# A change to a kernel

A Trainium2 kernel in Tile. Each change is traced through the code before it is run; then its result is given, and at the end why.

## The inputs

From the reference program:

~~~python
kernel_name = 'mk_decoder_postln_d2_seqx_r4_93d3ae'
~~~

The reference program's inputs, by name, type and shape:

~~~text
x: float32 [4, 512, 256]
ctx_1024: float32 [4, 512, 256]
mask_BxSxS2_bk1: bool [4, 512, 512]
L0_attn_fwd_in_proj_w: float32 [1024, 256]
L0_attn_fwd_conv_w: float32 [512, 4]
L0_attn_fwd_conv_b: float32 [512]
L0_attn_fwd_x_proj_w: float32 [48, 512]
L0_attn_fwd_dt_proj_w: float32 [512, 16]
L0_attn_fwd_dt_proj_b: float32 [512]
L0_attn_fwd_A_log: float32 [512, 16]
L0_attn_fwd_D: float32 [512]
L0_attn_fwd_out_proj_w: float32 [256, 512]
L0_attn_bwd_in_proj_w: float32 [1024, 256]
L0_attn_bwd_conv_w: float32 [512, 4]
L0_attn_bwd_conv_b: float32 [512]
L0_attn_bwd_x_proj_w: float32 [48, 512]
L0_attn_bwd_dt_proj_w: float32 [512, 16]
L0_attn_bwd_dt_proj_b: float32 [512]
L0_attn_bwd_A_log: float32 [512, 16]
L0_attn_bwd_D: float32 [512]
L0_attn_bwd_out_proj_w: float32 [256, 512]
L0_attn_ln_gamma: float32 [256]
L0_attn_ln_beta: float32 [256]
L0_xattn_w_q: float32 [16, 256, 64]
L0_xattn_w_k: float32 [16, 256, 64]
L0_xattn_w_v: float32 [16, 256, 64]
L0_xattn_w_o: float32 [1024, 256]
L0_xattn_b_o: float32 [256]
L0_xattn_gamma: float32 [256]
L0_xattn_beta: float32 [256]
L0_ffn_shared_up: float32 [1, 256, 1024]
L0_ffn_shared_down: float32 [1, 1024, 256]
L0_ffn_routed_up: float32 [8, 256, 1024]
L0_ffn_routed_down: float32 [8, 1024, 256]
L0_ffn_router_w: float32 [256, 8]
L1_attn_Wq: float32 [256, 256]
L1_attn_bq: float32 [256]
L1_attn_Wk: float32 [256, 256]
L1_attn_bk: float32 [256]
L1_attn_Wv: float32 [256, 256]
L1_attn_bv: float32 [256]
L1_attn_Wo: float32 [256, 256]
L1_attn_bo: float32 [256]
L1_attn_Wq_lsr: float32 [16, 16, 32]
L1_attn_Wk_lsr: float32 [16, 16, 32]
L1_xattn_W_Q: float32 [16, 256, 16]
L1_xattn_W_K: float32 [16, 256, 16]
L1_xattn_W_V: float32 [16, 256, 16]
L1_xattn_g_w: float32 [256, 256]
L1_xattn_g_b: float32 [256]
L1_xattn_out_w: float32 [256, 256]
L1_xattn_out_b: float32 [256]
L1_ffn_t_emb: float32 [4, 256]
L1_ffn_sw1: float32 [256, 512]
L1_ffn_sb1: float32 [512]
L1_ffn_sw3: float32 [256, 512]
L1_ffn_sb3: float32 [512]
L1_ffn_sw2: float32 [512, 256]
L1_ffn_sb2: float32 [256]
L1_ffn_w1: float32 [8, 256, 256]
L1_ffn_b1: float32 [8, 256]
L1_ffn_w2: float32 [8, 256, 256]
L1_ffn_b2: float32 [8, 256]
~~~

## The kernel

This version passes the check below. Parts that the changes do not touch are left out, as marked.

~~~python
from contextlib import ExitStack
import numpy as np
import concourse.bass as bass
import concourse.tile as tile
from concourse import mybir
from concourse._compat import with_exitstack
F32 = mybir.dt.float32
R32 = mybir.dt.float32r
U8 = mybir.dt.uint8
BF = mybir.dt.bfloat16
U32 = mybir.dt.uint32
I32 = mybir.dt.int32
# ... lines 13 to 16 left out
B, S, D = 4, 512, 256
NT = B * S
P = 128
TB = S // P
# ... lines 21 to 23 left out
NE = 8
# ... lines 25 to 52 left out
def layernorm4(nc, k, y, out, name):
    mv = k.small.tile([P, TB, 2], F32, name="ln_mv")
    for i in range(TB):
        st = k.small.tile([P, 6], F32, name="ln_st")
        nc.vector.bn_stats(st, y[:, i, :])
        nc.vector.bn_aggr(mv[:, i, :], st)
    r = rstd_of(nc, k.small, mv[:, :, 1], TB, k.nhalf, EPS, "ln", k)
    for i in range(TB):
        nc.vector.tensor_scalar(out[:, i, :], y[:, i, :], mv[:, i, 0:1], r[:, i : i + 1], ALU.subtract, ALU.mult)
def to_T(nc, k, x, name, pool, psum, tag, bufs=None, psum_bufs={}, tag_=None):
    xT = pool.tile([P, D // P, S], F32, name=name, tag=tag_ or name, bufs=bufs)
    for c in range(D // P):
        ps = psum.tile([P, S], F32, name=name + "_ps", tag=tag, **psum_bufs)
        for i in range(TB):
            nc.tensor.transpose(ps[:, i * P : (i + 1) * P], x[:, i, c * P : (c + 1) * P], k.ident)
        if c % 2:
            nc.scalar.copy(xT[:, c, :], ps)
# ... lines 70 to 89 left out
def mamba_pre(nc, tc, k, a, b, di, m, big, med, ps, dram):
# ... lines 91 to 94 left out
    src = a["xT"] if di == 0 else a["xTr"]
    nc.sync.dma_start(out=m.xT, in_=src[:, b, :].rearrange("(c p) t -> p c t", p=P))
# ... lines 97 to 119 left out
    nc.scalar.copy(dlb, pd)
# ... lines 121 to 127 left out
    nc.scalar.copy(m.C, pt)
# ... lines 129 to 146 left out
def mamba_scan(nc, tc, k, a, di, m, big, med, ps):
# ... lines 148 to 156 left out
    for n in range(NST + 1):
# ... lines 158 to 161 left out
        for c in range(4):
# ... lines 163 to 174 left out
            if len(late) > 1 or n == NST and c == 3:
                add(*late.pop(0))
# ... lines 177 to 223 left out
def softmax_rows(nc, k, sp, n, bias, scale, smp, small, name, z, bufs=3):
    sm = smp.tile([P, 512], F32, name=name + "_sm", bufs=bufs)
    mx = small.tile([P, 1], F32, name=name + "_mx")
    nc.vector.tensor_tensor_reduce(sm[:, 0:n], sp, bias, -scale, 3.0e38, ALU.add, ALU.min, accum_out=mx)
    nc.scalar.activation(sm[:, 0:n], sm[:, 0:n], AF.Exp, bias=mx, scale=-1.0, accum_out=z)
    return sm
# ... lines 230 to 233 left out
def xattn_keys(nc, k, a, kv, wp, med, ps):
    wk, wv = load_w(nc, wp, a["x_wk"], "x_wk"), load_w(nc, wp, a["x_wv"], "x_wv")
    for b in range(B):
        ctxT = med.tile([P, 2, S], F32, name="x_ctxT")
        nc.sync.dma_start(out=ctxT, in_=a["ctxT"][:, b, :].rearrange("(c p) t -> p c t", p=P))
        for c in range(8):
            pk = ps.tile([P, S], F32, name="x_pk", tag="kv")
# ... lines 241 to 243 left out
            nc.scalar.copy(hi, pk)
# ... lines 245 to 247 left out
            for n, t in enumerate((hi, lo)):
                nc.sync.dma_start(out=kv.k[n, b, c], in_=t.bitcast(F32))
        for i in range(TB):
            v = med.tile([P, 2, S], F32, name="x_vw")
            for c in range(2):
                pv = ps.tile([P, S], F32, name="x_pv", tag="kv")
                for kk in range(2):
                    nc.tensor.matmul(pv, lhsT=ctxT[:, kk, i * P : (i + 1) * P], rhs=wv[:, kk, c * S : (c + 1) * S], start=kk == 0, stop=kk == 1)
                nc.scalar.copy(v[:, c, :], pv)
                yield
            nc.sync.dma_start(out=kv.v[b, i], in_=v.rearrange("p c n -> p (c n)"))
def xattn(nc, tc, k, a, b, kv, xin, big, med, ps, xout):
# ... lines 260 to 264 left out
    cnt = k.small.tile([P, TB], F32, name="x_cnt")
# ... lines 266 to 275 left out
    def values(hg):
        v = big.tile([P, TB, D], F32, name="x_v", bufs=2)
        nc.sync.dma_start(out=v, in_=kv.v[b, :, :, hg * D : (hg + 1) * D].rearrange("i p n -> p i n"))
        return v
    def queries(pair, dst):
# ... lines 281 to 285 left out
        nc.scalar.copy(hi, pq)
# ... lines 287 to 298 left out
    def keys(pair):
        st = []
        for e in range(2):
            t = med.tile([P, S], R32, name="x_sk", bufs=4)
            for half in range(2):
                nc.sync.dma_start(out=t.bitcast(F32)[64 * half : 64 * half + 64, :], in_=kv.k[0, b, pair, 64 * e : 64 * e + 64, :])
            st.append(t)
        lo = med.tile([P, S], R32, name="x_kl", bufs=2)
        nc.sync.dma_start(out=lo.bitcast(F32), in_=kv.k[1, b, pair])
# ... lines 308 to 314 left out
    def settle(pair, z, pa, oT):
        h2 = pair % 2
        nc.vector.reciprocal(z, z)
        nc.vector.tensor_tensor(z, z, bc(cnt, 2, 2), ALU.add)
        kv.mark = z[0:1, 0, 0:1]
        zr = med.tile([P, TB, 2, 64], F32, name="x_zr")
        nc.scalar.copy(zr, z.unsqueeze(3).to_broadcast([P, TB, 2, 64]))
        pz = ps.tile([P, S], F32, name="x_pz", tag="xtp", bufs=2)
        for i in range(TB):
            nc.tensor.transpose(pz[:, i * P : (i + 1) * P], zr[:, i, :, :].rearrange("p h d -> p (h d)"), k.ident)
        zT = med.tile([P, S], F32, name="x_zT", tag="x_zr")
        nc.scalar.copy(zT, pz)
        yield
        nc.vector.tensor_tensor(oT[:, h2, :], pa, zT, ALU.mult)
        if h2:
            wo = wt["x_wo"]
            yield
            yield
            for j in range(2):
                po = ps.tile([P, 2, D], F32, name="x_po", tag="xtp", bufs=2)
                for i in range(2):
                    t0 = (2 * j + i) * P
                    for hh in range(2):
                        nc.tensor.matmul(po[:, i, :], lhsT=oT[:, hh, t0 : t0 + P], rhs=wo[:, hh, :], start=hh == 0, stop=hh == 1)
                nc.vector.tensor_tensor(cb[:, 2 * j : 2 * j + 2, :], po, cb[:, 2 * j : 2 * j + 2, :], ALU.add)
                yield
# ... lines 341 to 343 left out
    for pair in range(8):
# ... lines 345 to 352 left out
        pa = ps.tile([P, S], F32, name="x_pa", tag="xpa", bufs=1)
        z = k.small.tile([P, TB, 2], F32, name="x_z")
        ex, pts = {}, {}
        def score(i, e):
            sp = ps.tile([P, S], F32, name="x_sp", tag="xps", bufs=2)
            r = slice(64 * e, 64 * e + 64)
            qs = cur["q"][e][:, i * P : (i + 1) * P]
            nc.tensor.matmul(sp, lhsT=qs, rhs=cur["k"][e], start=True, stop=False)
            nc.tensor.matmul(sp, lhsT=qs[r, :], rhs=cur["kl"][r, :], start=False, stop=True)
            ex[i, e] = softmax_rows(nc, k, sp, S, mb[:, i, :], 0.125, med, k.small, "x", z[:, i, e : e + 1])
        def turn(i, e):
            tp = ps.tile([P, TB, P], F32, name="x_tp", tag="xtp", bufs=2)
            for j in range(TB):
                nc.tensor.transpose(tp[:, j, :], ex[i, e][:, j * P : (j + 1) * P], k.ident)
            pts[i, e] = med.tile([P, TB, P], F32, name="x_pT", bufs=4)
            nc.scalar.copy(pts[i, e], tp)
        def mix(i):
            for j in range(TB):
                for e in range(2):
                    c0 = h2 * P + e * 64
                    nc.tensor.matmul(pa[e * 64 : e * 64 + 64, i * P : (i + 1) * P], lhsT=v[:, j, c0 : c0 + 64], rhs=pts[i, e][:, j, :], start=j == 0, stop=j == TB - 1, tile_position=(0, e * 64), skip_group_check=True)
        for i in range(TB + 2):
            for e in range(2):
                if i < TB:
                    score(i, e)
                if 1 <= i <= TB:
                    turn(i - 1, e)
# ... lines 380 to 388 left out
            if i >= 2:
                mix(i - 2)
        pend = settle(pair, z, pa, oT)
# ... lines 392 to 395 left out
    mv = k.small.tile([P, TB, 2], F32, name="ln_mv")
    for i in range(TB):
        st = k.small.tile([P, 6], F32, name="ln_st")
        nc.vector.bn_stats(st, cb[:, i, :])
        nc.vector.bn_aggr(mv[:, i, :], st)
    sd = k.small.tile([P, TB], F32, name="x_sd")
    nc.gpsimd.tensor_scalar(sd, mv[:, :, 1], float(D) / (D - 1), None, ALU.mult)
    s2 = k.small.tile([P, TB], F32, name="x_s2")
# ... lines 404 to 406 left out
    z = cb if xout is None else xout
# ... lines 408 to 413 left out
    kv.out = z
def route(nc, k, lg, keep, pool, ps):
# ... lines 416 to 448 left out
    end = pool.tile([P, NE], F32, name="rt_end")
    nc.vector.tensor_tensor_scan(end, k.ones[:, 0:NE], nt, 0.0, ALU.mult, ALU.add)
    st = pool.tile([P, NE], F32, name="rt_st")
    nc.vector.tensor_tensor(st, end, nt, ALU.subtract)
# ... lines 453 to 464 left out
    nc.vector.tensor_tensor(te, bc(end, NTILE, 1), bc(k.iota8[:, 0:NTILE], NE, 2), ALU.is_le)
# ... lines 466 to 471 left out
def ffn_start(nc, k, a, m, wp, shp, xs, x2d):
# ... lines 473 to 476 left out
    m.sup = shp.tile([P, 2, 1024], F32, name="f_sup", tag="w0")
    m.sdn = shp.tile([P, 8, D], F32, name="f_sdn", tag="w1")
def ffn_up(nc, a, m, e, mark):
    t, n = ((m.sup, a["f_sup"]), (m.sdn, a["f_sdn"]))[e] if e < 2 else (m.wu[:, e - 2, :, :], a["f_rup"][e - 2])
    nc.gpsimd.tensor_copy(t[0:1, 0, 0:1], mark)
    nc.sync.dma_start(out=t, in_=n.rearrange("(c p) n -> p c n", p=P))
def ffn(nc, tc, k, a, accd, xs, xrt, yrt, m, wp, keep, med, ps):
# ... lines 484 to 493 left out
    for b in range(B):
        xT = to_T(nc, k, xs[b], "f_xT", med, ps, "fpt", bufs=4, tag_="f_hr")
        pg = ps.tile([P, TB, NE], F32, name="f_pg", tag="fpd")
        for i in range(TB):
            for kk in range(2):
                nc.tensor.matmul(pg[:, i, :], lhsT=xT[:, kk, i * P : (i + 1) * P], rhs=wr[:, kk, :], start=kk == 0, stop=kk == 1)
        nc.vector.tensor_copy(lg[:, b * TB : (b + 1) * TB, :], pg)
# ... lines 501 to 519 left out
    sc = []
    for j in range(NTB):
        for s in range(2):
            g = nc.gpsimd.indirect_dma_start(out=xrt, out_offset=bass.IndirectOffsetOnAxis(ap=m.slot[:, s, j : j + 1], axis=0), in_=xs[j // TB][:, j % TB, :], in_offset=None)
            for o in sc:
                tc.declare_no_dep(g.ins, o, reason="slots are distinct")
            sc.append(g.ins)
# ... lines 527 to 553 left out
    def turn(h):
        hT = med.tile([P, 8, P], F32, name="f_hT", bufs=2)
        for f in range(2):
            ph = ps.tile([P, TB, P], F32, name="f_ph", tag="fht", bufs=2)
            for c in range(4):
                nc.tensor.transpose(ph[:, c, :], h[:, f, c * P : (c + 1) * P], k.ident)
            if f:
                nc.scalar.copy(hT[:, 4 * f : 4 * f + 4, :], ph)
            else:
                nc.vector.tensor_copy(hT[:, 4 * f : 4 * f + 4, :], ph)
        return hT
# ... lines 565 to 574 left out
    for j in range(NTILE):
        hT = turn(h)
# ... lines 577 to 584 left out
def ffn_gather(nc, k, m, accd, yrt, xs, pool):
    for b in range(B):
# ... lines 587 to 615 left out
def attn_weights(nc, k, pool, a):
    w = pool.tile([P, 4, 2, D], F32, name="a_w", tag="w0")
    for i, n in enumerate("qkvo"):
        nc.sync.dma_start(out=w[:, i, :, :], in_=a["a_w" + n].rearrange("(c p) n -> p c n", p=P))
        setattr(k, "a_w" + n, w[:, i, :, :])
    r = pool.tile([P, 1540], F32, name="a_r", tag="w1")
    k.lsr = [r[:, 512 * i : 512 * i + 512].rearrange("p (c n) -> p c n", c=4) for i in range(2)]
    k.a_bv, k.a_bo = r[:, 1024:1280], r[:, 1280:1536]
    k.a_bq, k.a_bk = r[:, 1536:1538], r[:, 1538:1540]
    nc.gpsimd.memset(r[:, 0:1024], 0.0)
    for t, n in zip(k.lsr, ("a_lq", "a_lk")):
        for h in range(NH):
            c, i = h // 8 * 2 + h % 2, h % 8 // 2
            nc.sync.dma_start(out=t[(h % 8) * 16 : (h % 8) * 16 + 16, c, i * 32 : i * 32 + 32], in_=a[n][h])
    for t, n in ((k.a_bv, "a_bv"), (k.a_bo, "a_bo")):
        nc.scalar.dma_start(out=t, in_=a[n].partition_broadcast(P))
    for t, n in ((k.a_bq, "a_bq"), (k.a_bk, "a_bk")):
        nc.sync.dma_start(out=t, in_=a[n].rearrange("(c p) -> p c", p=P))
# ... lines 634 to 647 left out
    k.w2 = pool.tile([P, 8, 2, D], F32, name="g_w2")
    nc.sync.dma_start(out=k.w2, in_=a["g_w2"].rearrange("e (c p) n -> p e c n", p=P))
    nc.vector.tensor_scalar(k.w2, k.w2, 0.25, None, ALU.mult)
    k.gb1 = pool.tile([P, 8, 2], F32, name="g_gb1")
    nc.sync.dma_start(out=k.gb1, in_=a["g_b1"].rearrange("e (c p) -> p e c", p=P))
    k.bias2 = pool.tile([P, 8, D], F32, name="g_bias2")
def glu_bias(nc, k, pool, a):
    b2 = pool.tile([P, 8, D], F32, name="g_b2", bufs=1)
    nc.scalar.dma_start(out=b2, in_=a["g_b2"].partition_broadcast(P))
    for r in range(8):
        ea, eb = (3 * r) % 8, (3 * r + 7) % 8
        nc.gpsimd.tensor_tensor(k.bias2[:, r, :], b2[:, ea, :], b2[:, eb, :], ALU.add)
    nc.vector.tensor_scalar(k.g_b2s, k.g_b2s, 2.0, None, ALU.mult)
    nc.gpsimd.tensor_tensor(k.bias2, k.bias2, bc(k.g_b2s, 8, 1), ALU.add)
    nc.vector.tensor_scalar(k.bias2, k.bias2, 0.25, None, ALU.mult)
def fill_vpad(nc, vp, i, src, bias):
    sv = src.rearrange("p (g e d) -> p g e d", g=8, e=2)
    for e in range(2):
        dst = vp[:, i, :, e, e * 16 : e * 16 + 16]
        if bias is None:
            nc.scalar.copy(dst, sv[:, :, e, :])
        else:
            bv = bias.rearrange("p (g e d) -> p g e d", g=8, e=2)
            nc.vector.tensor_tensor(dst, sv[:, :, e, :], bv[:, :, e, :], ALU.add)
def l1_project(nc, tc, k, x, m, med, ps, dram):
    m.xT = to_T(nc, k, x, "a_xT", med, ps, m.tag, bufs=1)
    yield
    m.d = []
    qTs = []
    for wt, bt, nm in ((k.a_wq, k.a_bq, "q"), (k.a_wk, k.a_bk, "k")):
        qT = med.tile([P, 2, S], F32, name="a_T" + nm, bufs=1)
        qTs.append(qT)
        for c in range(2):
            pq = ps.tile([P, S], F32, name="a_pq", tag=m.tag)
            for kk in range(2):
                nc.tensor.matmul(pq, lhsT=wt[:, kk, c * P : (c + 1) * P], rhs=m.xT[:, kk, :], start=kk == 0, stop=kk == 1)
            nc.scalar.activation(qT[:, c, :], pq, AF.Identity, bias=bt[:, c : c + 1])
            yield
        m.d.append(dram.tile([2, NH, 32, S], F32, name="a_d" + nm))
    for c in range(4):
        for side in range(2):
            pq = ps.tile([P, S], F32, name="a_pq", tag=m.tag)
            nc.tensor.matmul(pq, lhsT=k.lsr[side][:, c, :], rhs=qTs[side][:, c // 2, :], start=True, stop=True)
            hi = med.tile([P, S], R32, name="a_hi", bufs=2)
            nc.scalar.copy(hi, pq)
            lo = med.tile([P, S], R32, name="a_lo", bufs=2)
            nc.vector.tensor_tensor(lo, pq, hi.bitcast(F32), ALU.subtract)
            for n, t in enumerate((hi, lo)):
                nc.sync.dma_start(out=m.d[side][n, 4 * c : 4 * c + 4, :, :].rearrange("r p t -> (r p) t"), in_=t.bitcast(F32))
            yield
def l1_stacks(nc, m, c4, big):
    st = []
    for side, parts in enumerate(((0, 1, 0), (0, 0, 1))):
        t = big.tile([96, 4, S], R32, name="a_s" + "qk"[side], bufs=3)
        for n, part in enumerate(parts):
            nc.sync.dma_start(out=t.bitcast(F32)[32 * n : 32 * n + 32, :, :], in_=m.d[side][part, 4 * c4 : 4 * c4 + 4, :, :].rearrange("r p t -> p r t"))
        st.append(t)
    return st
def l1_values(nc, k, m, ps):
    for j in range(2):
        pv = ps.tile([P, 2, D], F32, name="a_pv", tag=m.tag)
        for i in range(2):
            t0 = (2 * j + i) * P
            for kk in range(2):
                nc.tensor.matmul(pv[:, i, :], lhsT=m.xT[:, kk, t0 : t0 + P], rhs=k.a_wv[:, kk, :], start=kk == 0, stop=kk == 1)
            fill_vpad(nc, m.v, 2 * j + i, pv[:, i, :], k.a_bv)
        yield
def l1_out(nc, k, m, x, ps):
    nc.gpsimd.tensor_tensor(x, x, bc(k.a_bo, TB, 1), ALU.add)
    yield
    for j in range(2):
        two = slice(2 * j, 2 * j + 2)
        po = ps.tile([P, 2, D], F32, name="a_po", tag="pre")
        for i in range(2):
            t0 = (2 * j + i) * P
            for c in range(2):
                nc.tensor.matmul(po[:, i, :], lhsT=m.oT[:, c, t0 : t0 + P], rhs=k.a_wo[:, c, :], start=c == 0, stop=c == 1)
        nc.vector.tensor_tensor(x[:, two, :], po, x[:, two, :], ALU.add)
        yield
    layernorm4(nc, k, x, x, "a_ln")
# ... lines 728 to 752 stand in the diff
        else:
            nc.scalar.copy(pts[r][:, o : o + i + 1, :], tp[:, 0 : i + 1, :])
    def mix(m, c4, i):
        e = c4 % 2
        for j in range(i + 1):
            for r in range(4):
                nc.tensor.matmul(m.pa[32 * r : 32 * r + 32, i * P : (i + 1) * P], lhsT=m.v[:, j, c4 // 2 * 4 + r, e, :], rhs=pts[r][:, i * (i + 1) // 2 + j, :], start=e == 0 and i == 0, stop=e == 1 and i == TB - 1 and j == i, tile_position=(0, 32 * r), skip_group_check=True)
    def settle(m, c8):
        zs = k.small.tile([P, TB, 8], F32, name="a_zs", bufs=2)
        nc.vector.reciprocal(zs, m.z[:, :, c8 * 8 : c8 * 8 + 8])
        zr = med.tile([P, TB, 8, 16], F32, name="a_zr", bufs=1)
        nc.gpsimd.tensor_copy(zr, zs.unsqueeze(3).to_broadcast([P, TB, 8, 16]))
        pz = ps.tile([P, S], F32, name="a_pz", tag="pre")
        for i in range(TB):
            nc.tensor.transpose(pz[:, i * P : (i + 1) * P], zr[:, i, :, :].rearrange("p h d -> p (h d)"), k.ident)
# ... lines 768 to 785 stand in the diff
    nc.vector.tensor_tensor(dst[:, two, :], pp, ct[:, two, :], ALU.mult)
    rt = med.tile([P, 2, D], F32, name="r_rt", bufs=2)
    sw = lambda t: t.rearrange("p i (a t) -> p (i a) t", t=2)
    nc.vector.tensor_tensor(sw(rt), sw(pp)[:, :, ::-1], sw(st[:, two, :]), ALU.mult)
    nc.gpsimd.tensor_tensor(dst[:, two, :], dst[:, two, :], rt, ALU.add)
def ret_proj(nc, ps, src, wt, ip):
    pp = ps.tile([P, 2, D], F32, name="r_pp", tag="rp")
    for i in range(2):
        t0 = (2 * ip + i) * P
        for kk in range(2):
            nc.tensor.matmul(pp[:, i, :], lhsT=src[:, kk, t0 : t0 + P], rhs=wt[:, kk, :], start=kk == 0, stop=kk == 1)
    return pp
def ret_ctx(nc, tc, k, a, b, m, big, med, ps):
    ctxT = med.tile([P, 2, S], F32, name="r_ctxT", bufs=1)
    nc.sync.dma_start(out=ctxT, in_=a["ctxT"][:, b, :].rearrange("(c p) t -> p c t", p=P))
    m.vp = k.r_vpad[b % 2]
    v = big.tile([P, TB, D], F32, name="r_v", bufs=1)
    kx = big.tile([P, TB, D], F32, name="r_kx", bufs=1)
    for ip in range(2):
        pv = ret_proj(nc, ps, ctxT, k.r_wv, ip)
        nc.scalar.copy(v[:, 2 * ip : 2 * ip + 2, :], pv)
        for i in range(2):
            fill_vpad(nc, m.vp, 2 * ip + i, pv[:, i, :], None)
        yield
        rotate(nc, k, med, ret_proj(nc, ps, ctxT, k.r_wk, ip), k.cosk, k.sink, ip, kx)
        yield
    m.kE = big.tile([P, 2, 2, S], F32, name="r_kE", bufs=2)
    m.sb = big.tile([P, 2, TB - 1, P], F32, name="r_sb", bufs=2)
    for c in range(2):
        pt = ps.tile([P, S], F32, name="r_pt", tag="rp")
        for i in range(TB):
            nc.tensor.transpose(pt[:, i * P : (i + 1) * P], kx[:, i, c * P : (c + 1) * P], k.ident)
        nc.scalar.activation(m.kE[:, c, 0, :], pt, AF.Copy, scale=k.eo[:, 0:1])
        nc.scalar.activation(m.kE[:, c, 1, :], pt, AF.Copy, scale=k.eo[:, 1:2])
        yield
        pst = ps.tile([P, TB - 1, P], F32, name="r_pst", tag="rp")
        for i in range(TB - 1):
            nc.tensor.matmul(pst[:, i, :], lhsT=kx[:, i, c * P : (c + 1) * P], rhs=v[:, i, c * P : (c + 1) * P], start=True, stop=True)
        nc.vector.tensor_tensor(m.sb[:, c, :, :], pst, bc(k.bdm, TB - 1, 1), ALU.mult)
        for i in range(1, TB - 1):
            nc.gpsimd.tensor_tensor(m.sb[:, c, i, :], m.sb[:, c, i, :], m.sb[:, c, i - 1, :], ALU.add)
        yield
def ret_query(nc, tc, k, x, m, big, med, ps):
    xT = to_T(nc, k, x, "r_xT", med, ps, "rp", bufs=1)
    yield
    qx = big.tile([P, TB, D], F32, name="r_qx", bufs=1)
    m.gate = big.tile([P, TB, D], F32, name="r_gate", bufs=2)
    for ip in range(2):
        rotate(nc, k, med, ret_proj(nc, ps, xT, k.r_wq, ip), k.cosq, k.sinq, ip, qx)
        yield
        pg = ret_proj(nc, ps, xT, k.r_gw, ip)
        gl = med.tile([P, 2, D], F32, name="r_gl", bufs=1)
        nc.vector.tensor_tensor(gl, pg, bc(k.r_gb, 2, 1), ALU.add)
        th = med.tile([P, 2, D], F32, name="r_th", bufs=1)
        nc.scalar.activation(th, gl, AF.Tanh, scale=0.5)
        nc.vector.scalar_tensor_tensor(m.gate[:, 2 * ip : 2 * ip + 2, :], th, 1.0, gl, ALU.add, ALU.mult)
        yield
    m.qT = big.tile([P, 2, S], F32, name="r_qT", bufs=2)
    for c in range(2):
        pt = ps.tile([P, S], F32, name="r_pt", tag="rp")
        for i in range(TB):
            nc.tensor.transpose(pt[:, i * P : (i + 1) * P], qx[:, i, c * P : (c + 1) * P], k.ident)
        nc.scalar.copy(m.qT[:, c, :], pt)
        yield
def ret_norm(nc, k, x, m, ret, ip, med, ps):
    pn = ps.tile([P, 2, D], F32, name="r_pn", tag="rp")
    for i in range(2):
        for c in range(2):
            nc.tensor.transpose(pn[:, i, c * P : (c + 1) * P], ret[:, c, i * P : (i + 1) * P], k.ident)
    g = lambda t: t.rearrange("p i (h d) -> p (i h) d", d=16)
    mu = k.small.tile([P, 2 * NH], F32, name="r_mu", bufs=2)
    nc.vector.tensor_reduce(mu, g(pn), AX.X, ALU.add)
    nc.vector.tensor_scalar(mu, mu, 1.0 / 16, None, ALU.mult)
    xm = med.tile([P, 2, D], F32, name="r_xm", bufs=2)
    nc.vector.tensor_tensor(g(xm), g(pn), bc(mu, 16, 2), ALU.subtract)
    sq = med.tile([P, 2, D], F32, name="r_sq", bufs=1)
    nc.scalar.activation(sq, xm, AF.Square)
    yield
    va = k.small.tile([P, 2 * NH], F32, name="r_va", bufs=2)
    nc.vector.tensor_reduce(va, g(sq), AX.X, ALU.add)
    nc.gpsimd.tensor_scalar(va, va, 4.0 / 16, 4.0 * EPS, ALU.mult, ALU.add)
    rs = k.small.tile([P, 2 * NH], F32, name="r_rs", bufs=2)
# ... lines 868 to 877 left out
    nc.scalar.copy(yT, pt)
# ... lines 879 to 885 left out
def ret_mix(nc, tc, k, x, m, big, med, ps):
    nc.gpsimd.tensor_tensor(x, x, bc(k.r_ob, TB, 1), ALU.add)
    cells = [(ip, c, g) for ip in range(2) for c in range(2) for g in range(4)]
    norms = []
    sm, pr, ret = {}, {}, {}
    for t in range(len(cells) + 1):
        if t < len(cells):
            ip, c, g = cells[t]
            q = slice(32 * g, 32 * g + 32)
            ss = ps.tile([P, 2, 2, P], F32, name="r_ss", tag="ss")
            for i in range(2):
                t0 = (2 * ip + i) * P
                for e in range(2):
                    nc.tensor.matmul(ss[:, i, e, :], lhsT=m.kE[q, c, e, t0 : t0 + P], rhs=m.qT[q, c, t0 : t0 + P], start=True, stop=True, tile_position=(32 * g, 0))
# ... lines 900 to 902 left out
        if t > 0:
            ip, c, g = cells[t - 1]
            if g == 0:
                pr = ps.tile([P, 2 * P], F32, name="r_pr", tag="pr")
                for n, i in enumerate(i for i in (2 * ip, 2 * ip + 1) if i > 0):
                    o = (i % 2) * P
                    nc.tensor.matmul(pr[:, o : o + P], lhsT=m.sb[:, c, i - 1, :], rhs=m.qT[:, c, i * P : (i + 1) * P], start=n == 0, stop=False, skip_group_check=True)
            for e in range(2):
                for i in range(2):
                    nc.tensor.matmul(pr[32 * g : 32 * g + 32, i * P : (i + 1) * P], lhsT=m.vp[:, 2 * ip + i, c * 4 + g, e, :], rhs=sm[t - 1][:, i, e, :], start=False, stop=e == 1 and i == 1, tile_position=(0, 32 * g), skip_group_check=True)
            if g == 3:
                if c == 0:
                    ret = med.tile([P, 2, 2 * P], F32, name="r_ret", bufs=2)
                nc.scalar.copy(ret[:, c, :], pr)
# ... lines 917 to 925 left out
def l1_ffn(nc, tc, k, b2, xTb, big, med, ps, out):
    N2 = 2 * S
    hs = big.tile([P, 4, N2], F32, name="g_hs", bufs=1)
    for bb in range(2):
        sl = slice(bb * S, bb * S + S)
        for c in range(4):
            p1 = ps.tile([P, S], F32, name="g_p1", tag="aps")
            p3 = ps.tile([P, S], F32, name="g_p3", tag="aps")
            for pp, wt in ((p1, k.g_s1), (p3, k.g_s3)):
                for kk in range(2):
                    nc.tensor.matmul(pp, lhsT=wt[:, kk, c * P : (c + 1) * P], rhs=xTb[:, kk, sl], start=kk == 0, stop=kk == 1)
            ah = med.tile([P, S], F32, name="g_ah")
            nc.scalar.activation(ah, p1, AF.Identity, scale=0.5, bias=k.g_b1h[:, c : c + 1])
            th = med.tile([P, S], F32, name="g_th")
            nc.scalar.activation(th, ah, AF.Tanh)
            nc.vector.scalar_tensor_tensor(ah, th, 1.0, ah, ALU.add, ALU.mult)
            nc.vector.scalar_tensor_tensor(hs[:, c, sl], p3, k.g_b3s[:, c : c + 1], ah, ALU.add, ALU.mult)
    outv = out.rearrange("(g i r) d -> g r i d", g=2, r=8)
    for r in range(8):
        xr = [xTb[:, kk, r::8] for kk in range(2)]
        hr = []
        for e in ((3 * r) % 8, (3 * r + 7) % 8):
            pe = ps.tile([P, 2, P], F32, name="g_pe", tag="aps")
            hh = med.tile([P, 2, P], F32, name="g_hh", bufs=4)
            for f in range(2):
                for kk in range(2):
                    nc.tensor.matmul(pe[:, f, :], lhsT=k.w1[:, e, kk, f * P : (f + 1) * P], rhs=xr[kk], start=kk == 0, stop=kk == 1)
                nc.scalar.activation(hh[:, f, :], pe[:, f, :], AF.Gelu, bias=k.gb1[:, e, f : f + 1])
            hr.append((e, hh))
        py = ps.tile([P, D], F32, name="g_py", tag="aps")
        for c in range(4):
            nc.tensor.matmul(py, lhsT=hs[:, c, r::8], rhs=k.g_s2[:, c, :], start=c == 0, stop=False)
        for kk in range(2):
            nc.tensor.matmul(py[:, kk * P : (kk + 1) * P], lhsT=xr[kk], rhs=k.ident, start=False, stop=False)
        for n, (e, hh) in enumerate(hr):
            for f in range(2):
                nc.tensor.matmul(py, lhsT=hh[:, f, :], rhs=k.w2[:, e, f, :], start=False, stop=n == 1 and f == 1)
        y = med.tile([P, D], F32, name="g_y")
        nc.vector.tensor_tensor(y, py, k.bias2[:, r, :], ALU.add)
        st = k.small.tile([P, 6], F32, name="g_st")
        nc.vector.bn_stats(st, y)
        mv = k.small.tile([P, 2], F32, name="g_mv")
        nc.vector.bn_aggr(mv, st)
        rs = rstd_of(nc, k.small, mv[:, 1:2], 1, k.nhalf, EPS, "g", k)
        nc.vector.tensor_scalar(y, y, mv[:, 0:1], rs, ALU.subtract, ALU.mult)
        nc.sync.dma_start(out=outv[b2, r], in_=y)
@with_exitstack
def body(ctx, tc, a, stage=6, src=None, frm=0):
    nc = tc.nc
    k = K()
    const = ctx.enter_context(tc.tile_pool(name="const", bufs=1))
    for n in ("ident", "rev"):
        t = const.tile([P, P], F32, name="c_" + n)
        nc.sync.dma_start(out=t, in_=a["c_" + n])
        setattr(k, n, t)
    k.nhalf = const.tile([P, 2 * NH], F32, name="nhalf")
    nc.gpsimd.memset(k.nhalf, -0.5)
    k.phalf = const.tile([P, NH], F32, name="phalf")
    nc.gpsimd.memset(k.phalf, 0.5)
    k.ln_g = load_row(nc, const, a["ln_g"], D, "ln_g")
    k.ln_b = load_row(nc, const, a["ln_b"], D, "ln_b")
    dram1 = ctx.enter_context(tc.tile_pool(name="dram1", bufs=1, space=bass.MemoryType.DRAM))
    x2d = dram1.tile([NT, D], F32, name="x2d")
    rows = lambda t, b: t[b * S : (b + 1) * S, :].rearrange("(i p) d -> p i d", p=P)
    outf = a["out"].rearrange("b s d -> (b s) d")
    def drive(g, n):
        for _ in range(n):
            if next(g, False) is False:
                return
    def opener(stack, prefix):
        def pool(name, bufs=1, **kw):
            if kw.get("space") != bass.MemoryType.DRAM:
                kw["reuse_waits"] = "tile"
            return stack.enter_context(tc.tile_pool(name=prefix + name, bufs=bufs, **kw))
        return pool
    end = lambda: iter(())
    def finish(xs):
        for b in range(B):
            nc.sync.dma_start(out=rows(outf, b), in_=xs[b])
    cu, ca = ExitStack(), ExitStack()
    with ExitStack() as c1:
        pool = lambda name, bufs, **kw: c1.enter_context(tc.tile_pool(name=name, bufs=bufs, **kw))
        k.small = pool("small0", 8)
# ... lines 1009 to 1014 stand in the diff
        mstack = ExitStack()
        mpool = opener(mstack, "m")
        right = dict(side="right")
        mwp, mbig, mmed = mpool("w", **right), mpool("big", **right), mpool("med", **right)
        mps = mpool("ps", space=PSUM, **right)
        kstack = ExitStack()
        kpool = opener(kstack, "k")
        kg = xattn_keys(nc, k, a, kv, kpool("w"), kpool("med", 2), kpool("ps", 3, space=PSUM))
        x1, ms = {}, {}
        def pre(it):
            ms[it] = K()
            return mamba_pre(nc, tc, k, a, it // 2, it % 2, ms[it], mbig, mmed, mps, dram)
        def attend(b):
            yield from xattn(nc, tc, k, a, b, kv, x1[b], x.big, x.med, x.ps, xa[b] if b == B - 1 and stage > 2 else None)
            x2 = kv.out
            if b < B - 1 or stage <= 2:
                nc.gpsimd.dma_start(out=rows(outf if stage == 2 else x2d, b), in_=x2)
            yield
        if src is None:
            g0 = pre(0)
            next(g0)
            mamba_weights(nc, tc, k, mwp, a)
            drive(g0, 99)
        else:
            x2d = src
        xs_, out = [], end()
        def step(n):
            while n and xs_:
                if next(xs_[0], False) is False:
                    xs_.pop(0)
                else:
                    n -= 1
        last = 2 * B - 1
        def close(it):
            yield from mamba_out(nc, tc, k, a, it % 2, ms[it], mmed, mps)
            if it % 2:
                b = it // 2
                x1[b] = x.med.tile([P, TB, D], F32, name="x1", bufs=2)
                mamba_post(nc, tc, k, a, b, ms[it - 1].yo, ms[it].yo, mmed, mps, x1[b])
                if stage == 1:
                    nc.sync.dma_start(out=rows(outf, b), in_=x1[b])
                else:
                    xs_.append(attend(b))
            yield
        x = K()
        for it in range(2 * B if src is None else 0):
            nx = pre(it + 1) if it < last else end()
            for n, c in mamba_scan(nc, tc, k, a, it % 2, ms[it], mbig, mmed, mps):
                if c == 0:
                    drive(out, 1)
                if c == 2 and n >= 4:
                    drive(nx, 1)
                if it < 2:
                    drive(kg, 1 if c % 2 else 0)
                elif c != 1:
                    step(1)
            if it == 1:
                drive(kg, 999)
                kstack.close()
                xpool = opener(c1, "x")
                x.big, x.med = xpool("big"), xpool("med")
                x.ps = xpool("ps", space=PSUM)
# ... lines 1077 to 1082 stand in the diff
        small = opener(ctx, "l")("small", 4, side="right")
        shp = opener(ca, "a")("w", side="right")
        fm = K()
# ... lines 1086 to 1092 stand in the diff
            step(1)
            if e < NE + 2 and kv.mark is not old:
                for _ in range(2 if e else 3):
                    if e < NE + 2:
                        ffn_up(nc, a, fm, e, kv.mark)
                        e += 1
                old = kv.mark
    if stage <= 2:
        cu.close()
        return
    if frm >= 3:
        for b in range(B):
            nc.sync.dma_start(out=xa[b], in_=rows(src, b))
    def shared_psum(pool, bufs):
        ps = pool("ps", space=PSUM)
        p = K()
        p.tile = lambda s, d, name, tag: ps.tile(s, d, name=name, tag=tag, bufs=bufs[tag])
        return p
    k.small = small
    xrt = dram1.tile([NTILE * P, D], F32, name="xrt")
    yrt = dram1.tile([NTILE * P, D], F32, name="yrt")
    accd = dram1.tile([NT, D], F32, name="accd")
    keep = opener(ctx, "f")("keep")
    gg = end()
    with ExitStack() as cf:
        if frm < 3:
# ... lines 1119 to 1125 stand in the diff
    ret_weights(nc, k, rpool("w"), a)
    with ExitStack() as c:
        pool = opener(c, "a")
        big, med, adram = pool("big"), pool("med"), pool("dram", 2, space=bass.MemoryType.DRAM)
        psa = shared_psum(pool, {"pre": 2, "asp": 3, "atp": 2, "apa": 1})
        if frm < 3:
            gg = ffn_gather(nc, k, fm, accd, yrt, xa, med)
        if stage == 3:
            drive(gg, 99)
        vpad = make_vpad(nc, pool("v"), "a_vpad", 2)
        st, ms = {}, [K() for _ in range(B)]
        for b in range(B):
            ms[b].v, ms[b].tag = vpad[b % 2], "pre" if b else "asp"
        def project(b):
            if b < B:
                yield from l1_project(nc, tc, k, xa[b], ms[b], med, psa, adram)
                yield from l1_values(nc, k, ms[b], psa)
        def stacks(g):
            if g < 4 * B:
                st[g] = l1_stacks(nc, ms[g // 4], g % 4, big)
        set_consts(nc, k, big, a, (("cmask", S),))
        if frm < 4 and stage > 3:
            drive(gg, 5)
# ... lines 1149 to 1159 stand in the diff
                if q % 2:
                    drive(og, 1)
                else:
                    drive(pg, 1)
                if q % 16 == 1:
                    stacks(n // 16 + 2)
            drive(l1_out(nc, k, ms[B - 1], xa[B - 1], psa), 99)
    ca.close()
    if stage in (3, 4):
        cr.close()
        return finish(xa)
    cg = ExitStack()
    gpool = opener(cg, "g")
    gw = gpool("w", side="right")
    with ExitStack() as c:
        pool = opener(c, "r")
        big, med = pool("big"), pool("med", 2)
        psr = shared_psum(pool, {"rp": 3, "ss": 3, "pr": 2})
        k.r_vpad = make_vpad(nc, pool("v"), "r_vpad", 2)
        ms = [K() for _ in range(B)]
        def lead(b):
            yield from ret_ctx(nc, tc, k, a, b, ms[b], big, med, psr)
            yield from ret_query(nc, tc, k, xa[b], ms[b], big, med, psr)
        if frm < 5:
            drive(lead(0), 99)
        for b in range(B if frm < 5 else 0):
            nx = lead(b + 1) if b + 1 < B else end()
            for _ in ret_mix(nc, tc, k, xa[b], ms[b], big, med, psr):
                drive(nx, 1)
            drive(nx, 99)
            if b == 0:
                glu_weights(nc, k, gw, a)
    cr.close()
    if stage == 5:
        cg.close()
        return finish(xa)
    with cg:
        big, med = gpool("big"), gpool("med", 2)
        psg = shared_psum(gpool, {"aps": 8})
        glu_bias(nc, k, med, a)
        for b2 in range(2):
            xTb = big.tile([P, 2, 2 * S], F32, name="g_xTb", bufs=1)
            for bb in range(2):
                for c in range(2):
                    pt = psg.tile([P, S], F32, name="g_pt", tag="aps")
                    for i in range(TB):
                        nc.tensor.transpose(pt[:, i * P : (i + 1) * P], xa[2 * b2 + bb][:, i, c * P : (c + 1) * P], k.ident)
                    nc.scalar.copy(xTb[:, c, bb * S : bb * S + S], pt)
            l1_ffn(nc, tc, k, b2, xTb, big, med, psg, outf)
def constants():
    c = {}
    c["upper"] = np.triu(np.ones((P, P), np.float32), 1)
    c["ones"] = np.ones((P, P), np.float32)
    full = lambda v: np.ascontiguousarray(np.broadcast_to(np.asarray(v, np.float32), (P, len(v))))
    c["iota8"] = full(np.arange(NTILE))
    c["iota128"] = full(P * np.arange(NTB))
    c["seg"] = full((np.arange(P) % NTB != 0).astype(np.float32))
    c["ident"] = np.eye(P, dtype=np.float32)
    c["rev"] = np.ascontiguousarray(np.eye(P, dtype=np.float32)[::-1])
    i = np.arange(P)
    c["tri"] = (i[:, None] <= i[None, :]).astype(np.float32)
    c["bdm"] = (i[:, None] // 16 == i[None, :] // 16).astype(np.float32)
    c["eo"] = np.stack([(i // 16) % 2 == 0, (i // 16) % 2 == 1], 1).astype(np.float32)
    cm = np.zeros((P, S), np.float32)
    cm[:, S - P :] = np.where(i[None, :] > i[:, None], np.float32(BIG), np.float32(0))
    c["cmask"] = cm
    hd = D // NH
    base = (np.arange(0, hd, 2, dtype=np.float64) + 0.4 * hd) / (1.4 * hd)
    power = np.arange(-(S // 2), S - S // 2, dtype=np.float64)[:, None] / 512.0
    scale = base[None, :] ** power
    freq = 1.0 / 10000.0 ** (np.arange(hd // 2, dtype=np.float64) / (hd // 2))
    ang = np.arange(S, dtype=np.float64)[:, None] * freq[None, :]
    gam = 1.0 - np.exp(np.linspace(np.log(1.0 / 32.0), np.log(1.0 / 512.0), NH))
    dec = gam[None, :] ** np.arange(S, dtype=np.float64)[:, None]
    sgn = np.tile([-1.0, 1.0], hd // 2)
    for nm, sc, dc in (("q", scale, dec), ("k", 1.0 / scale, 1.0 / dec)):
        co = np.repeat(np.cos(ang) * sc, 2, axis=1)
        si = np.repeat(np.sin(ang) * sc, 2, axis=1) * sgn
        c["cos" + nm] = (co[:, None, :] * dc[:, :, None]).reshape(S, D).astype(np.float32)
        c["sin" + nm] = (si[:, None, :] * dc[:, :, None]).reshape(S, D).astype(np.float32)
    return {"c_" + n: v for n, v in c.items()}
def layout(i):
    T = lambda v: np.transpose(np.asarray(v))
    f = lambda n: np.asarray(i[n])
    x, ctx = f("x"), f("ctx_1024")
    d = {
        "x": x,
        "xT": np.transpose(x, (2, 0, 1)),
        "xTr": np.transpose(x[:, ::-1, :], (2, 0, 1)),
        "ctx": ctx,
        "ctxT": np.transpose(ctx, (2, 0, 1)),
# ... lines 1251 to 1264 left out
    heads = lambda v: np.transpose(np.asarray(v), (1, 0, 2)).reshape(D, -1)
# ... lines 1266 to 1285 left out
    return {n: np.ascontiguousarray(v) for n, v in d.items()}
def kernel(**inputs):
# ... lines 1288 to 1294 left out
    a["out"] = nc.dram_tensor("out_0_dram", (B, S, D), F32, kind="ExternalOutput").ap()
# ... lines 1296 to 1299 left out
~~~

## The check

Each version is built for the chip and then run in the instruction-level simulator with its race detector on. The run must end, and the outputs must be finite and agree with the reference within bounds. A version can fail by a data race, a semaphore race, a deadlock, NaN or inf, wrong values, a read of memory that it has not written, or a refusal by the build. The simulator fills memory that was never written with NaN and refuses most reads of bytes that still belong to an earlier tile. Tile gives a tile its slot at its first write; tiles of one tag take their slots in the order in which the code first writes them, while other ready work may be reordered; a deadlock over slots is found when the kernel is built.

## Change 1, to the kernel above

~~~diff
--- before.py
+++ after.py
@@ -728,25 +728,31 @@
     yield
 def l1_heads(nc, tc, k, ms, st, big, med, ps, LAG=2):
     cells = [(b, c4, r, i) for b in range(B) for c4 in range(4) for r in range(4) for i in range(TB)]
-    ex, pts = {}, {}
+    sc, ex, tps, pts = {}, {}, {}, {}
     def score(b, c4, r, i):
         m = ms[b]
         if c4 == r == i == 0:
             m.z = k.small.tile([P, TB, NH], F32, name="a_z", bufs=2)
             m.oT = big.tile([P, 2, S], F32, name="a_oT", bufs=2)
-        h = c4 // 2 * 8 + 2 * r + c4 % 2
         n = (i + 1) * P
         sp = ps.tile([P, S], F32, name="a_sp", tag="asp")
         sq, sk = st[4 * b + c4]
         nc.tensor.matmul(sp[:, 0:n], lhsT=sq[:, r, i * P : (i + 1) * P], rhs=sk[:, r, 0:n], start=True, stop=True)
-        ex[b, c4, r, i] = softmax_rows(nc, k, sp[:, 0:n], n, k.cmask[:, S - n : S], 1.0 / np.sqrt(32.0).item(), med, k.small, "a", m.z[:, i, h : h + 1], bufs=6)
+        sc[b, c4, r, i] = sp
+    def weigh(b, c4, r, i):
+        h = c4 // 2 * 8 + 2 * r + c4 % 2
+        n = (i + 1) * P
+        ex[b, c4, r, i] = softmax_rows(nc, k, sc.pop((b, c4, r, i))[:, 0:n], n, k.cmask[:, S - n : S], 1.0 / np.sqrt(32.0).item(), med, k.small, "a", ms[b].z[:, i, h : h + 1], bufs=6)
     def turn(b, c4, r, i):
-        if i == 0:
-            pts[r] = med.tile([P, 10, P], F32, name="a_pT", bufs=5)
         tp = ps.tile([P, TB, P], F32, name="a_tp", tag="atp")
         e = ex.pop((b, c4, r, i))
         for j in range(i + 1):
             nc.tensor.transpose(tp[:, j, :], e[:, j * P : (j + 1) * P], k.ident)
+        tps[b, c4, r, i] = tp
+    def settle_turn(b, c4, r, i):
+        if i == 0:
+            pts[r] = med.tile([P, 10, P], F32, name="a_pT", bufs=5)
+        tp = tps.pop((b, c4, r, i))
         o = i * (i + 1) // 2
         if i % 2:
             nc.vector.tensor_copy(pts[r][:, o : o + i + 1, :], tp[:, 0 : i + 1, :])
@@ -768,18 +774,24 @@
         zT = med.tile([P, S], F32, name="a_zT", bufs=1)
         nc.scalar.copy(zT, pz)
         nc.vector.tensor_tensor(m.oT[:, c8, :], m.pa, zT, ALU.mult)
-    for t in range(len(cells) + LAG):
-        if t < len(cells):
-            score(*cells[t])
-        if t >= LAG:
-            b, c4, r, i = cells[t - LAG]
-            turn(b, c4, r, i)
-            if r == 3:
-                if c4 % 2 == 0 and i == 0:
-                    ms[b].pa = ps.tile([P, S], F32, name="a_pa", tag="apa")
-                mix(ms[b], c4, i)
-                if c4 % 2 and i == TB - 1:
-                    settle(ms[b], c4 // 2)
+    D0, D1, D2, D3 = LAG
+    for t in range(len(cells) + D3):
+        at = lambda d: cells[t - d] if 0 <= t - d < len(cells) else None
+        if at(0):
+            score(*at(0))
+        if at(D0):
+            weigh(*at(D0))
+        if at(D1):
+            turn(*at(D1))
+        if at(D2):
+            settle_turn(*at(D2))
+        if at(D3) and at(D3)[2] == 3:
+            b, c4, r, i = at(D3)
+            if c4 % 2 == 0 and i == 0:
+                ms[b].pa = ps.tile([P, S], F32, name="a_pa", tag="apa")
+            mix(ms[b], c4, i)
+            if c4 % 2 and i == TB - 1:
+                settle(ms[b], c4 // 2)
         yield t
 def rotate(nc, k, med, pp, ct, st, ip, dst):
     two = slice(2 * ip, 2 * ip + 2)
@@ -1009,6 +1021,7 @@
         wp = pool("w0", 1)
         dram = pool("dram", 2, space=bass.MemoryType.DRAM)
         kv = K()
+        kv.mark = None
         kv.k = dram1.tile([2, B, 8, P, S], F32, name="kvk")
         kv.v = dram1.tile([B, TB, P, 1024], F32, name="kvv")
         xattn_weights(nc, k, wp, a)
@@ -1077,6 +1090,7 @@
             drive(nx, 99)
             out = close(it)
         drive(out, 99)
+        kstack.close()
         mstack.close()
         xp = ctx.enter_context(tc.tile_pool(name="xp", bufs=1, side="right", reuse_waits="tile"))
         xa = [xp.tile([P, TB, D], F32, name=f"xa{b}") for b in range(B)]
@@ -1086,7 +1100,7 @@
         ffn_start(nc, k, a, fm, opener(cu, "f")("up", side="right"), shp, xa, x2d)
         while len(xs_) > 1:
             step(1)
-        for b in range(B - 1):
+        for b in range(B - 1 if src is None else 0):
             nc.gpsimd.dma_start(out=xa[b], in_=rows(x2d, b))
         old, e = kv.mark, 0
         while xs_:
@@ -1119,7 +1133,7 @@
             fpool = opener(cf, "f")
             fg = ffn(nc, tc, k, a, accd, xa, xrt, yrt, fm, fpool("down"), keep, fpool("med"), fpool("ps", 2, space=PSUM))
             drive(fg, 99)
-            attn_weights(nc, k, shp, a)
+        attn_weights(nc, k, shp, a)
     cu.close()
     cr = ExitStack()
     rpool = opener(cr, "r")
@@ -1149,11 +1163,11 @@
             drive(project(0), 99)
             stacks(0)
             stacks(1)
-            pg, og, LAG = end(), end(), 2
+            pg, og, LAG = end(), end(), (1, 3, 4, 5)
             for n in l1_heads(nc, tc, k, ms, st, big, med, psa, LAG):
                 b, q = divmod(n, 64)
                 drive(gg, 1 if n % 2 else 0)
-                if q == LAG and b > 0:
+                if q == LAG[3] and b > 0:
                     og = l1_out(nc, k, ms[b - 1], xa[b - 1], psa)
                 if q == 12:
                     pg = project(b + 1)
~~~

### Trace

1. The hunks, in order.
- `l1_heads`, first part: `score` keeps only the matmul into `sp` (tag "asp"). A new `weigh` calls `softmax_rows` (tag of `a_sm`, bufs=6). `turn` keeps the transposes into `tp` (tag "atp"). A new `settle_turn` allocates `pts[r]` (`a_pT`, bufs=5) and copies `tp` out. New dicts are `sc` and `tps`.
- `l1_heads`, loop: four distances D0..D3 replace the one LAG, and `mix` runs at D3.
- `kv.mark = None` is added at set-up.
- An additional `kstack.close()` comes before `mstack.close()`.
- The reload of `xa[b]` from `x2d` depends on `src is None`.
- `attn_weights` moves out of `if frm < 3`.
- The caller sets `LAG = (1, 3, 4, 5)` and uses `q == LAG[3]`.

2. Is the stage tuple handled properly? `D0, D1, D2, D3 = LAG` gives 1, 3, 4, 5. `at = lambda d: cells[t - d] if 0 <= t - d < len(cells) else None` is called in its own iteration, so `t` is current. There are 4·4·4·4 = 256 cells, and the loop runs t = 0..260. A cell is a non-empty tuple, hence true, even (0,0,0,0). The last mix is cell 255 at t = 260. The range is complete.

3. Does "asp" (3 banks) hold? At t, `score` writes sp(t), then `weigh` reads sp(t-1). sp(t) takes the slot of sp(t-3), whose reader ran at iteration t-2. At most two tiles are live. For b = 0 the projection also uses "asp", but `drive(project(0), 99)` is issued before the loop. There is no slot cycle. In total the PSUM banks are pre 2 + asp 3 + atp 2 + apa 1 = 8, as before.

4. Does `a_sm` (6) hold? `weigh` writes cell t-1 and `turn` reads cell t-3, so three tiles are live. The first trip is t=1 for cell 0, read at t=3. `sc.pop` and `ex.pop` each find a key placed 1 and 2 iterations earlier.

5. Does "atp" (2 banks) hold? At t, `turn(t-3)` writes tp(t-3) while tp(t-4) still waits for `settle_turn` later in that iteration. The slot needed is that of tp(t-5), copied out in iteration t-1. Two live tiles fit two slots, and the reader of the older one precedes in program order. No deadlock follows. `settle_turn` copies with `nc.vector.tensor_copy` or `nc.scalar.copy`, PSUM to SBUF in F32, both legal.

6. Does `mix` still see the right `pts`? `mix` is indexed by the Python dict: `rhs=pts[r][:, i * (i + 1) // 2 + j, :]` for r in 0..3. `settle_turn` rebinds the entry: `if i == 0: pts[r] = med.tile([P, 10, P], ...)`. Cells in order for b=0: index = 16·c4 + 4·r + i.
- t=16: settle_turn of cell 12 = (0,0,3,0), new `pts[3]`. Mix of cell 11 has r=2, so none.
- t=17: settle_turn of cell 13. Mix of cell 12, i=0, reads block 0 of pts[0..3], all written.
- t=18: settle_turn of cell 14, mix i=1, blocks 1..2, written.
- t=19: settle_turn of cell 15 = (0,0,3,3), mix i=2, blocks 3..5, written.
- t=20: `at(D2)` = cells[16] = (0,1,0,0). Its i is 0, so `pts[0]` becomes a new tile, and only block 0 is copied in (`o = 0`, `o : o + i + 1` is 0:1). Later in that iteration `at(D3)` = cells[15] = (0,0,3,3), with r == 3, so `mix(ms[0], 0, 3)` runs.

7. Following t=20: i = 3 gives block indices 6 + j for j = 0..3. For r = 0 the operand is `pts[0][:, 6:10, :]` of the tile just made for c4 = 1. Its blocks 6..9 are written by `settle_turn(0,1,0,3)`, cell 19, at t = 23. The mix at t = 20 therefore reads bytes that this tile has not written.

8. Could something save it? The old tile's blocks 6..9 for c4=0 sit in another slot: `bufs=5`, the four tiles of c4=0 hold four slots and the new one takes the fifth. The dict no longer names the old one. The dependency tracker orders by access, so the later copy of blocks 6..9 merely waits for this matmul; it does not move ahead. Before the change `turn` and `mix` of one cell shared an iteration, so r=0 of the next group came after mix i=3; the one-step gap between D2 and D3 removes that. It is no race or cycle, but a read with no producer. The bytes either were never filled or hold what earlier pools at that address left.

9. Does it recur? At each group's end: cell 31 mixes at t=36 after settle_turn of cell 32, and so on. There the slot may hold an older `a_pT` tile's data. Only the final group, cell 255 at t=260, has no successor. The read at t=20 is the first.

10. `pa`: tile made at mix of cell 12 (t=17), settled after cell 31 (t=36), next made at cell 44 (t=49). One bank suffices. `m.z` and `m.oT` have 2 buffers, and the settle for b ends at q=4 of b+1, before b+2 begins.

11. `q == LAG[3]`: cell 63 settles at t=68, q=4. `l1_out` for b-1 is created at n=69, q=5. At n=256..260, q ends at 4, so no second `l1_out` of the last batch. `project(b+1)` starts at q=12, after the last mix of b-1 at q=4 reads `vpad[(b+1)%2]`. This closes. `stacks` are read only by `score` at unchanged times.

12. `kv.mark = None` is replaced in `settle` of `xattn`; `old = kv.mark` merely gets a defined start. A second `kstack.close()` on an already closed ExitStack does nothing in the full run. With `src is None` the reload range is still B-1. `attn_weights` still follows `drive(fg, 99)` in the same `with` block when frm = 0.

13. Weighing: the one fault is the rebinding of `pts[0]` ahead of mix i=3, certain on every schedule since it is fixed in program order. It meets uninitialised or stale SBUF in a TensorE operand at t=20. The form may vary between a refusal and NaN in `pa`, with the read itself coming first. The forecast is a failure by a read of unwritten or stale memory.

Verdict before the run: it reads memory that it has not written, or goes out of bounds (chance of passing: 3 in 100).

### Result

The version read memory that it had not written, or went out of bounds.

~~~text
RuntimeError: Attempt to read data for sbuf tensor a_pT_17686 (id: 3062) accessed memory that's potentially conflicting with
  - f_wu_12537 (line 476, id: 2344)
~~~

## Trying a fix

Steps 6 to 8 hold. a_pT_17686 is a tile whose blocks 6..9 are read at t=20 before any write; its address still counts as bytes of f_wu_12537, the earlier owner. Mix of the old group must precede the rebinding; moving settle_turn after it keeps all four distances.

~~~diff
--- before.py
+++ after.py
@@ -784,6 +784,4 @@
         if at(D1):
             turn(*at(D1))
-        if at(D2):
-            settle_turn(*at(D2))
         if at(D3) and at(D3)[2] == 3:
             b, c4, r, i = at(D3)
@@ -793,4 +791,6 @@
             if c4 % 2 and i == TB - 1:
                 settle(ms[b], c4 // 2)
+        if at(D2):
+            settle_turn(*at(D2))
         yield t
 def rotate(nc, k, med, pp, ct, st, ip, dst):
~~~

At t=20 the mix of cell 15 now reads the old pts[0], and only then does cell 16 rebind it. Cell 12 was copied at t=16, before its mix at t=17, so no mix loses its operand. The five a_pT slots and two atp banks keep their counts, since each tp is still copied before the turn that takes its slot. A second fault behind the first, in the moved weights or pool closings, is the remaining risk, judged small. Chance of passing: 88 in 100.

The patched version passed the check.

The run confirms that the fault is gone and that the check finds no second one behind it; the patched version was not run on a chip. The patch cures the fault: each mix now looks up its tiles before `pts[r]` is rebound for the next group. All four distances stay, and what it gives up is the issue of the copy ahead of `mix` and `settle` in an iteration. Keying `pts` by group as well as `r` would also keep the old tile within reach of its mix.

## Why change 1 failed

A Python dict key is resolved when the code is traced, so `mix` reads whatever tile `pts[r]` names at that point, and no wait can bring the old tile back. The rule comes from the code, and the message confirms it. Before the change, `turn` and `mix` of a cell shared an iteration, so `pts[0]` was rebound one iteration after the old group's last mix. On a chip the failing version's r = 0 matmuls would multiply foreign bytes.

The trace in hindsight. Steps 6 and 7 decided it and hold on a recount: the hand-run from t=16 to t=20 puts the rebinding one call before the mix. Step 8 left open whether the bytes were unfilled or held data of earlier pools; the message points to an earlier tile's bytes. The recurrences in step 9 were not reached in the failing run, since the simulator stopped first; the same reordering closes them in the patched version.

To carry over. When a change moves the producer of a tile and its consumer apart in program order, check, at each group boundary above all, that the Python name or dict key of the tile is not rebound before the delayed consumer looks it up.
